# Two cross-attention layers with ternary and FP4-quantized feed-forward blocks

A Trainium2 kernel in Tile, and a series of changes to it. Each change is traced through the code, then its result is given.

The main loop runs `n` over 16 attention jobs: eight batches through `attention16`, then eight through `attention8`. Scores and value products run on the tensor engine into PSUM, the maxima and the adding of the masks on the vector engine, and the exponentials on the scalar engine. Projections, feed-forward work and weight quantization are Python generators; `fill` draws their pieces by tensor-engine time in `owed`, and `pace` draws them by vector time in `behind`. A yielded pair names those two costs in that order. Tile orders reads and writes of tiles and hands out the slots of each tag, while `pin` walks the instructions and links those of one engine in code order with `add_manual_dep`.

## The inputs

The reference program's inputs, by name, type and shape:

~~~text
x: float32 [8, 224, 512]
ctx_1024: float32 [8, 750, 512]
mask_BxSxS2_bf1: bool [8, 224, 750]
g_xattn: float32 [2]
g_ffn: float32 [2]
L0_xattn_Wq: float32 [512, 512]
L0_xattn_Wk: float32 [512, 512]
L0_xattn_Wv: float32 [512, 512]
L0_xattn_Wo: float32 [512, 512]
L0_ffn_w1: float32 [2048, 512]
L0_ffn_conv_w: float32 [2048, 1, 3]
L0_ffn_conv_b: float32 [2048]
L0_ffn_w2: float32 [512, 2048]
L1_xattn_Wq: float32 [512, 512]
L1_xattn_Wkv: float32 [512, 1024]
L1_xattn_Wo: float32 [512, 512]
L1_ffn_w_gate: float32 [1408, 512]
L1_ffn_w_up: float32 [1408, 512]
L1_ffn_w_down: float32 [512, 1408]
~~~

## The kernel

This version passes the check below. Parts that the changes do not touch are left out, as marked.

~~~python
from contextlib import ExitStack
import concourse.bass as bass
import concourse.tile as tile
from concourse import mybir
from concourse.masks import make_identity
F32 = mybir.dt.float32
BF16 = mybir.dt.bfloat16
U8 = mybir.dt.uint8
I32 = mybir.dt.int32
AF = mybir.ActivationFunctionType
ALU = mybir.AluOpType
AX = mybir.AxisListType
B, S, D = 8, 224, 512
M = 750
TP = 112
TF = 128
NF = B * S // TF
NT = S // TP
KC = D // 128
MH = M // 2
CP = 125
NKT = M // CP
# ... lines 23 to 26 left out
CW = 352
QW = 704
BLK = 16
EPS = 1e-5
ROUND = 12582912.0
EXPONENT = 0x7F800000
STEP = 1.5 * 2.0**22
DOWN = 1.0 - 2.0**-23
MASKED = 3.0e38
class Net:
    def __init__(self, ctx, tc, t, out):
        self.ctx, self.tc, self.nc, self.t, self.out = ctx, tc, tc.nc, t, out
        self.flip = 0
    def pool(self, stack, name, bufs=1, side=None, space=None):
        kw = {}
        if side is not None:
            kw["side"] = side
        if space is not None:
            kw["space"] = space
        return stack.enter_context(self.tc.tile_pool(name=name, bufs=bufs, **kw))
    def ps(self, tag, shape, dtype=F32):
        pool, bufs = (self.psum, {"m": 2, "t": 1}[tag]) if tag in "mt" else self.core[tag]
        return pool.tile(shape, dtype, tag=tag, name=f"ps_{tag}", bufs=bufs)
    def psum_pool(self, stack, **tags):
        pool = self.pool(stack, "core", space=bass.MemoryType.PSUM)
        self.core.update({tag: (pool, bufs) for tag, bufs in tags.items()})
    def evac(self, dst, src):
        self.flip ^= 1
        if self.flip:
            self.nc.scalar.copy(dst, src)
        else:
            self.nc.vector.tensor_copy(dst, src)
    def setup(self):
# ... lines 60 to 64 left out
        self.ident = c.tile([128, 128], F32, name="ident")
        make_identity(nc, self.ident)
        self.ident16 = c.tile([128, 128], BF16, name="ident16")
        nc.vector.tensor_copy(self.ident16, self.ident)
        self.pick = [c.tile([128, KC, CP], BF16, name=f"pick{n}") for n in range(2)]
        self.spread_r = c.tile([128, KC, 128], BF16, name="spread")
        for g in range(KC):
            for heads, pick in zip((16, 8), self.pick):
                one = c.tile([128, 1], F32, name="one", bufs=2)
# ... lines 74 to 76 left out
            own = c.tile([128, 2], F32, name="own", bufs=2)
# ... lines 78 to 83 left out
        self.stat = [
            [c.tile([TP, NT, 128], BF16, name=f"stat{layer}_{n}") for n in range(2)]
# ... lines 86 to 89 left out
        self.ones = c.tile([128, 128], F32, name="ones")
        nc.gpsimd.memset(self.ones, 1.0)
        self.neghalf = c.tile([128, NT], F32, name="neghalf")
        nc.gpsimd.memset(self.neghalf, -0.5)
        graw = c.tile([128, 4], F32, name="graw")
        nc.sync.dma_start(out=graw, in_=t["gates"])
        self.gate = c.tile([128, 4], F32, name="gate")
        nc.scalar.activation(self.gate, graw, AF.Tanh)
        self.cw = c.tile([128, NC0, 3], F32, name="cw")
        self.cb = c.tile([128, NC0], F32, name="cb")
# ... lines 100 to 102 left out
        self.mid = [dram.tile([S, D], F32, name=f"mid{b}") for b in range(B)]
        self.last = dram.tile([B * S, D], F32, name="last")
        self.wd = dram.tile([128, NC1, D], F32, name="wd_quantized")
        self.xp = self.pool(self.ctx, "x", side="left")
    def load_x(self, src):
        x = self.xp.tile([TP, NT, D], F32, name="x", bufs=3)
        self.nc.sync.dma_start(out=x, in_=src.rearrange("(t p) d -> p t d", p=TP))
        return x
    def store_x(self, dst, x):
        self.nc.sync.dma_start(out=dst.rearrange("(t p) d -> p t d", p=TP), in_=x)
    def norm_stats(self, x):
        nc = self.nc
        mv = self.small.tile([TP, NT, 2], F32, name="mv")
        for i in range(NT):
            st = self.small.tile([TP, 6], F32, name="st")
            nc.vector.bn_stats(st, x[:, i, :])
            nc.vector.bn_aggr(mv[:, i, :], st)
        ve = self.small.tile([TP, NT], F32, name="ve")
        nc.vector.tensor_scalar(ve, mv[:, :, 1], EPS, None, ALU.add)
        rstd = self.small.tile([TP, NT], F32, name="rstd")
        nc.gpsimd.tensor_tensor(rstd, ve, self.neghalf[:TP], ALU.pow)
        return mv, rstd
    def normed(self, pool, x, i, mv, rstd):
        xn = pool.tile([TP, D], F32, name="xn")
        self.nc.vector.tensor_scalar(
            xn, x[:, i, :], mv[:, i, 0:1], rstd[:, i : i + 1], ALU.subtract, ALU.mult
        )
        return xn
    def transposed(self, dst, src, i):
        nc = self.nc
        half = src.dtype == BF16
        pt = self.ps("t", [128, KC, TP], BF16 if half else F32)
        ident = self.ident16 if half else self.ident
        for k in range(KC):
            nc.tensor.transpose(pt[:, k, :], src[:, k * 128 : (k + 1) * 128], ident[:TP, :TP])
        nc.scalar.copy(dst[:, :, i * TP : (i + 1) * TP], pt)
    def diagonals(self, cols):
        diags = []
        for col in cols:
            diags.append(self.small.tile([TP, TP], F32, name="diag", bufs=2))
            self.nc.vector.tensor_scalar(diags[-1], self.ident[:TP, :TP], col, None, ALU.mult)
        return diags
    def spread(self, dst, diags):
        nc = self.nc
        pb = self.ps("t", [128, S])
        for i, diag in enumerate(diags):
            nc.tensor.matmul(
                pb[:, i * TP : (i + 1) * TP], lhsT=self.ones[:TP, :], rhs=diag, start=True, stop=True
            )
        nc.scalar.copy(dst, pb)
    def pin(self):
        last = {}
        for ins in list(self.nc.cur_bb.bb.instructions):
# ... lines 156 to 161 left out
            if ins.engine in last:
                self.tc.add_manual_dep(
# ... lines 164 to 171 left out
    def piece(self, queues):
# ... lines 173 to 183 left out
        return None
    def fill(self, us, *queues):
        while self.owed < us and self.piece(queues) is not None:
            pass
        self.owed = max(self.owed - us, 0)
    def pace(self, us, *queues):
        while self.behind < us and self.piece(queues) is not None:
            if self.apart:
                break
    def finish(self, queue):
        while self.piece([queue]) is not None:
            pass
        self.owed = 0
    def weight(self, name, ap):
        w = self.wpool.tile([128, KC, D], F32, name=name)
        self.nc.sync.dma_start(out=w, in_=ap.rearrange("(k p) e -> p k e", p=128))
        self.w[name] = w
    def load_ctx(self, n, c):
        ctx_b = self.t["ctx"][n % B].rearrange("(k p) m -> p k m", p=128)
        cx = self.att.tile([128, KC, MH], F32, name="cx", bufs=2)
        self.nc.sync.dma_start(out=cx, in_=ctx_b[:, :, c * MH : (c + 1) * MH])
        self.jobs.setdefault(n, {"b": n % B, "cx": []})["cx"].append(cx)
    def load_rest(self, n):
        b, job = n % B, self.jobs[n]
        job["x"] = self.load_x(self.t["x"][b] if n < B else self.mid[b])
        if n >= B:
            job["raw"] = self.load_masks(b)
    def keys(self, n, c, g):
        nc, job = self.nc, self.jobs[n]
        if "kT" not in job:
            job["kT"] = [
                self.att.tile([128, M], F32, name="kT", bufs=2 * KC) for _ in range(KC)
# ... lines 216 to 229 left out
    def queries(self, n):
# ... lines 231 to 234 left out
        xnT = pool.tile([128, KC, S], F32, name="xnT")
# ... lines 236 to 240 left out
        qT = job["qT"] = pool.tile([128, KC, S], F32, name="qT", bufs=2)
# ... lines 242 to 256 left out
    def keys_queries(self, n):
        q = self.queries(n)
        for c in range(2):
            for g in range(KC):
                yield from self.keys(n, c, g)
                if (c, g) in ((0, 0), (0, 1), (0, 3), (1, 0), (1, 1)):
                    yield next(q)
                if (c, g) == (1, 2):
                    yield from q
    def values(self, n):
        nc, job = self.nc, self.jobs[n]
        v = job["v"] = []
        for j in range(NKT):
            v.append(self.att.tile([CP, D], F32, name="v", bufs=NKT))
            c, at = divmod(j * CP, MH)
            pv = self.ps("m", [CP, D])
            for k in range(KC):
                nc.tensor.matmul(
                    pv,
                    lhsT=job["cx"][c][:, k, at : at + CP],
                    rhs=self.w["wv"][:, k, :],
                    start=k == 0,
                    stop=k == KC - 1,
                )
                if k < KC - 1:
                    yield 0.86, 0
            self.copy(v[j], pv)
            if n + 1 < 2 * B:
                if j % (NKT // 2) == NKT // 2 - 1:
                    self.load_ctx(n + 1, c)
                if j == NKT // 2 - 1:
                    self.load_rest(n + 1)
            yield 0.86, 0
# ... lines 290 to 313 left out
    def stat_rows(self, n, val):
        nc, pool = self.nc, self.att
        per, some = val.shape[2:]
        st = self.stat[n // B][n % 2]
        rows = st.rearrange("p t (h r) -> p t h r", h=per)[:, :, :, : 3 * some]
        rows = rows.rearrange("p t h (n c) -> p t h n c", c=3)
        left = val
        for part in range(3):
            piece = rows[:, :, :, :, part]
            nc.vector.tensor_copy(piece, left)
            if part < 2:
                rest = pool.tile([TP, NT, per, some], F32, name="rest", bufs=2)
                for i in range(NT):
                    nc.vector.tensor_tensor(rest[:, i], left[:, i], piece[:, i], ALU.subtract)
                left = rest
        def transposed():
            pt = self.ps("t", [128, NT, TP], BF16)
            for i in range(NT):
                nc.tensor.transpose(pt[:, i, :], st[:, i, :], self.ident16[:TP, :TP])
            sT = pool.tile([128, S], BF16, name="sT", bufs=2)
            nc.vector.tensor_copy(sT, pt.rearrange("p t q -> p (t q)"))
            return sT
        return transposed
    def weights_minus_max(self, heads, pick, sT, start):
        nc = self.nc
        for score, r, g, _, _ in heads:
            nc.tensor.matmul(
                score,
                lhsT=pick[r, g, :],
                rhs=sT[r, :].unsqueeze(1).to_broadcast([r.stop - r.start, 2, S]),
                start=start,
                stop=False,
            )
        for j in range(2):
            for score, r, _, q, k in heads:
                nc.tensor.matmul(
                    score[:, j * S : (j + 1) * S],
                    lhsT=k[r, j * CP : (j + 1) * CP],
# ... lines 352 to 355 left out
    def attention16(self, n, early, late, beside):
        nc, pool, job = self.nc, self.att, self.jobs[n]
        kT, qT = job["kT"], job["qT"]
        rows = [slice(h * 32, (h + 1) * 32) for h in range(4)]
        part = pool.tile([TP, NT, KC, 4, 2], F32, name="part")
        for g in range(KC):
            for i in range(NT):
                for c in range(2):
                    sc = self.ps("quad", [TP, 4, 512])
                    for h, r in enumerate(rows):
                        nc.tensor.matmul(
                            sc[:, h, :MH],
                            lhsT=qT[r, g, i * TP : (i + 1) * TP],
                            rhs=kT[g][r, c * MH : (c + 1) * MH],
                            start=True,
                            stop=True,
                        )
                    nc.vector.tensor_reduce(part[:, i, g, :, c], sc[:, :, :MH], AX.X, ALU.max)
                    self.behind = 0
                    if n and g > 1 and (i, c) in ((0, 1), (1, 1)):
                        self.pace(0.1, beside)
                        self.fill(3.7 if self.behind > 0.5 else 1.72, early, late)
                    else:
                        self.fill(1.72, early, late)
                        if self.behind > 0.5:
                            self.fill(0.86, early)
        val = pool.tile([TP, NT, KC, 4], F32, name="val")
        nc.vector.tensor_reduce(
            val.rearrange("p t g h -> p (t g h)"),
            part.rearrange("p t g h c -> p (t g h) c"),
            AX.X,
            ALU.max,
            negate=True,
        )
        transposed = self.stat_rows(n, val.rearrange("p t g h -> p t h g"))
        self.fill(3.3, early, late)
        self.finish(early)
        sT = transposed()
        self.fill(0.7, late)
        self.behind = 0
        aT = job["aT"] = pool.tile([128, KC, S], F32, name="aT")
        for g in range(KC):
            pa = self.ps("pa", [128, 2, S])
            for j0 in range(0, NKT, 2):
                pw = self.ps("quad", [CP, 4, 512])
                k = kT[g][:, j0 * CP : (j0 + 2) * CP]
                self.weights_minus_max(
                    [(pw[:, h, : 2 * S], r, g, qT[:, g, :], k) for h, r in enumerate(rows)],
                    self.pick[0], sT, True,
                )
                p = pool.tile([CP, 4, 2 * S], F32, name="p", bufs=2)
                nc.scalar.activation(p, pw[:, :, : 2 * S], AF.Exp)
                self.behind = max(self.behind - 5.8, 0)
                self.pace(1.5, beside)
                self.fill(2.05, late)
                self.pace(4.0 if j0 + 2 < NKT else 0.5, beside)
                self.owed = 0
                for which in range(2):
                    for j in (j0, j0 + 1):
                        for h, r in enumerate(rows):
                            col = g * 128 + h * 32
                            nc.tensor.matmul(
                                pa[r, which, :],
                                lhsT=self.ones[:CP, r] if which else job["v"][j][:, col : col + 32],
                                rhs=p[:, h, (j - j0) * S : (j - j0 + 1) * S],
                                start=j == 0 and which == 0,
                                stop=j == NKT - 1 and which == 1,
                            )
            inv = pool.tile([128, 2, S], F32, name="inv")
            nc.vector.reciprocal(inv[:, 0, :], pa[:, 1, :])
            nc.vector.tensor_tensor(aT[:, g, :], pa[:, 0, :], inv[:, 0, :], ALU.mult)
            self.behind += 2.0
        self.finish(late)
    def load_masks(self, b):
        nc, t = self.nc, self.t
        raws = []
        for i in range(NT):
            raws.append(self.att.tile([TP, M], U8, name="mraw", bufs=2))
            nc.sync.dma_start(out=raws[i], in_=t["mask"][b, i * TP : (i + 1) * TP, :])
        rawT = self.att.tile([CP, NKT, S], U8, name="mrawT")
        nc.sync.dma_start(out=rawT, in_=t["maskT"][b].rearrange("(j p) q -> p j q", p=CP))
        return raws, rawT
    def masks(self, raws, rawT):
        nc = self.nc
        masks = []
        for raw in raws:
            mb = self.att.tile([TP, 2, MH], BF16, name="mbias", bufs=2)
            nc.gpsimd.tensor_scalar(
                mb.rearrange("p c k -> p (c k)"), raw, -1.0, MASKED, ALU.add, ALU.mult
            )
            masks.append(mb)
        maskT = self.att.tile([CP, NKT, S], BF16, name="maskT")
        nc.gpsimd.tensor_scalar(maskT, rawT, -1.0, MASKED, ALU.add, ALU.mult)
        return masks, maskT
    def attention8(self, n, early, late, beside):
        self.copy = self.nc.vector.tensor_copy
        nc, pool, job = self.nc, self.att, self.jobs[n]
        kT, qT = job["kT"], job["qT"]
        rows = [slice(h * 64, (h + 1) * 64) for h in range(2)]
        masks, maskT = self.masks(*job["raw"])
        val = pool.tile([TP, NT, 2, 2, KC], F32, name="val8")
        total = pool.tile([TP, NT, 2, KC], F32, name="total")
        for g in range(KC):
            for i in range(NT):
# ... lines 460 to 469 left out
                for h in range(2):
                    src = sc[h][:, :, :MH]
                    mx = self.small.tile([TP, 1], F32, name="mx")
                    nc.vector.tensor_tensor_reduce(
                        out=src,
                        in0=src,
                        in1=masks[i],
                        scale=1.0,
                        scalar=-MASKED,
                        op0=ALU.add,
# ... lines 480 to 486 left out
                    )
                self.fill(3.85, early, late)
                if n > B + 1 or g > 1:
                    self.behind = 0
                    self.pace(0.1, beside)
        nc.vector.reciprocal(val[:, :, :, 1, :], total)
        transposed = self.stat_rows(n, val.rearrange("p t h w g -> p t h (w g)"))
        self.finish(early)
        self.copy = nc.scalar.copy
        self.fill(4.0, late)
        sT = transposed()
        self.fill(0.7, late)
        self.behind = 0
        aT = job["aT"] = pool.tile([128, KC, S], F32, name="aT")
        before = None
        def values(g, j0, p, pa, inv):
            for j in (j0, j0 + 1):
                for h, r in enumerate(rows):
                    col = g * 128 + h * 64
                    nc.tensor.matmul(
                        pa[r, g % 2, :],
                        lhsT=job["v"][j][:, col : col + 64],
                        rhs=p[:, h, (j - j0) * S : (j - j0 + 1) * S],
                        start=j == 0,
                        stop=j == NKT - 1,
                    )
            if g % 2 and j0 + 2 == NKT:
                nc.vector.tensor_tensor(aT[:, g - 1 : g + 1, :], pa, inv, ALU.mult)
        for g in range(KC):
            for j0 in range(0, NKT, 2):
                pw = self.ps("half", [CP, 2, 512])
                k = kT[g][:, j0 * CP : (j0 + 2) * CP]
                self.weights_minus_max(
                    [(pw[:, h, : 2 * S], r, g, qT[:, g, :], k) for h, r in enumerate(rows)],
                    self.pick[1], sT, True,
                )
                both = pw[:, :, : 2 * S]
                nc.vector.tensor_tensor(
                    both.rearrange("p h (j q) -> p h j q", j=2),
                    both.rearrange("p h (j q) -> p h j q", j=2),
                    maskT[:, j0 : j0 + 2, :].unsqueeze(1).to_broadcast([CP, 2, 2, S]),
                    ALU.add,
                )
                p = pool.tile([CP, 4, 2 * S], F32, name="p", bufs=2)[:, :2, :]
                nc.scalar.activation(p, both, AF.Exp)
                if n <= B + 1:
                    self.behind = max(self.behind - 3.2, 0)
                    self.pace(1.5, beside)
                elif n < 2 * B - 1:
                    self.behind = 0
                    self.pace(0.1, beside)
                self.fill({B: 2.3, 2 * B - 1: 2.4}.get(n, 1.5), late)
                if n <= B + 1:
                    self.owed = 0
                if n == 2 * B - 1:
                    self.behind = 0
                    self.pace(0.1, beside)
                if before is not None:
                    values(*before)
                if g % 2 == 0 and j0 == 0:
                    pi = self.ps("t", [128, 2, S])
                    for k in range(2):
                        nc.tensor.matmul(
                            pi[:, k, :],
                            lhsT=self.spread_r[:, g + k, :],
                            rhs=sT,
                            start=True,
                            stop=True,
                        )
                    inv = pool.tile([128, 2, S], F32, name="inv")
                    nc.vector.tensor_copy(inv, pi)
                    pa = self.ps("pa", [128, 2, S])
                before = g, j0, p, pa, inv
        self.fill(2.0, late)
        values(*before)
        self.finish(late)
    def ternary(self, stage, dst, src):
        nc = self.nc
        part = self.small.tile([128, 8], F32, name="part", bufs=2)
        pieces = []
        for i in range(8):
            pieces.append(stage.tile([128, HID0 // 2], F32, name="wst", bufs=8))
            nc.sync.dma_start(out=pieces[i], in_=src(i))
        for i in range(8):
            nc.vector.tensor_reduce(
                part[:, i : i + 1], pieces[i], AX.X, ALU.add, apply_absolute_value=True
            )
            yield 0, 1.2
        psum = self.ps("t", [128, 8])
        nc.tensor.matmul(psum, lhsT=self.ones, rhs=part, start=True, stop=True)
        tot = self.small.tile([128, 1], F32, name="wtot", bufs=2)
        nc.vector.tensor_reduce(tot, psum, AX.X, ALU.add)
        mean = stage.tile([128, 1], F32, name="wmean", bufs=2)
        nc.vector.tensor_scalar(mean, tot, 1.0 / (D * HID0), 1e-5, ALU.mult, ALU.max)
        inv = self.small.tile([128, 1], F32, name="winv", bufs=2)
        nc.vector.reciprocal(inv, mean)
        for i in range(8):
            ch = pieces[i]
            nc.vector.tensor_scalar(ch, ch, inv, 1.0, ALU.mult, ALU.min)
            nc.vector.tensor_scalar(ch, ch, -1.0, ROUND, ALU.max, ALU.add)
            nc.vector.tensor_scalar(dst(i), ch, ROUND, None, ALU.subtract)
            yield 0, 1.9
        return mean
    def ffn0_weights(self, pool, stage):
        t = self.t
        self.w1 = pool.tile([128, KC, HID0], BF16, name="w1")
        self.w2 = pool.tile([128, NC0, D], BF16, name="w2")
        w2 = self.w2.rearrange("p (i c) e -> p i (c e)", c=4)
        def piece(i):
            return i // 2, slice(i % 2 * (HID0 // 2), (i % 2 + 1) * (HID0 // 2))
        def at(m, i):
            r, cols = piece(i)
            return m[:, r, cols]
        def src(m, i):
            r, cols = piece(i)
            return t[m][r * 128 : (r + 1) * 128, cols]
# ... lines 603 to 605 left out
        self.worth1 = pool.tile([128, 1], F32, name="worth1")
        nc.vector.tensor_scalar(self.worth1, m1, 1.0 / 127.0, None, ALU.mult)
        self.worth2 = pool.tile([128, 1], F32, name="worth2")
# ... lines 609 to 611 left out
    def ffn0_setup(self, pool):
        self.hp = [pool.tile([128, 2, S + 2], F32, name=f"hp{i}") for i in range(2)]
        for h in self.hp:
            self.nc.gpsimd.memset(h, 0.0)
    def row_scales(self, most, least, worth):
        nc = self.nc
        mc = self.small.tile([TP, 1], F32, name="mc")
        nc.vector.tensor_scalar(mc, most, least, None, ALU.max)
        rc = self.small.tile([TP, 1], F32, name="rc")
        nc.vector.reciprocal(rc, mc)
        up = self.small.tile([TP, 1], F32, name="up")
        nc.vector.tensor_scalar(up, rc, 127.0, None, ALU.mult)
        down = self.small.tile([TP, 1], F32, name="down", bufs=6)
        nc.vector.tensor_tensor(down, mc, worth[:TP], ALU.mult)
        return up, down
    def ffn0(self, pool, n):
# ... lines 628 to 631 left out
        xqT = pool.tile([128, KC, S], BF16, name="xqT")
        downs, xqs = [], []
        for i in range(NT):
            xn = self.normed(pool, x, i, mv, rstd)
            most = self.small.tile([TP, 1], F32, name="most")
# ... lines 637 to 640 left out
            xqs.append(pool.tile([TP, D], BF16, name="xq", bufs=2))
# ... lines 642 to 648 left out
        bc = pool.tile([128, S], F32, name="bc")
# ... lines 650 to 652 left out
        hs = job["hs"] = pool.tile([128, NC0, S], F32, name="hs")
        mx = pool.tile([128, 2, S], F32, name="hmx")
        top = mx[:, 0, :]
        ys = {}
        def product(g):
# ... lines 658 to 670 left out
            y = ys[g] = pool.tile([128, 2, S], F32, name="y", bufs=3)
# ... lines 672 to 680 left out
        def taps(g):
            hp, y = self.hp[g % len(self.hp)], ys[g]
            for c in range(2):
                for tap, at in ((0, 0), (2, 2)):
                    nc.vector.scalar_tensor_tensor(
                        y[:, c, :],
                        hp[:, c, at : at + S],
                        self.cw[:, 2 * g + c, tap : tap + 1],
                        y[:, c, :],
                        ALU.mult,
                        ALU.add,
                    )
# ... lines 693 to 727 left out
        most = [self.small.tile([TP, 1], F32, name="most") for _ in range(NT)]
# ... lines 729 to 736 left out
        diags = self.diagonals(ups)
        yield 0.3, 2.4, True
        uc = pool.tile([128, S], F32, name="bc")
        self.spread(uc, diags)
        yield 0.4, 0, True
        hq = job["hq"] = (
            hs.rearrange("p c t -> p (c t)").bitcast(BF16).rearrange("p (c t) -> p c t", c=NC0)
        )
        for c in range(0, NC0, 4):
            part = slice(c, c + 4)
            nc.vector.tensor_tensor(
                hs[:, part, :], hs[:, part, :], uc.unsqueeze(1).to_broadcast([128, 4, S]), ALU.mult
            )
            nc.vector.tensor_scalar(
                hq[:, part, :S], hs[:, part, :], ROUND, -ROUND, ALU.add, ALU.add
            )
            yield 0, 1.7
    def ffn0_out(self, n, banks="t"):
        nc, job = self.nc, self.jobs[n]
        x, hq = job["x"], job["hq"]
        for i in range(NT):
            po = self.ps(banks[i % len(banks)], [TP, D])
            for c in range(NC0):
                nc.tensor.matmul(
                    po,
                    lhsT=hq[:, c, i * TP : (i + 1) * TP],
# ... lines 763 to 765 left out
                )
                if c % 4 == 3 and c < NC0 - 1:
                    yield 0.86, 0
            xi = x[:, i, :]
            nc.vector.scalar_tensor_tensor(xi, po, job["downs"][i], xi, ALU.mult, ALU.add)
            yield 0.86, 0.9
        self.store_x(self.mid[job["b"]], x)
    def fp4(self, *args):
        for _ in self.fp4_steps(*args):
            pass
    def fp4_steps(self, pool, dst, src, n, bufs=1):
        nc = self.nc
        rows, nb = src.shape[0], n // BLK
        def new(name, width):
            if isinstance(pool, dict):
                return pool[name]
            most = D if n <= D else QW
            full = most * width // n
            return pool.tile([rows, full], F32, name=f"{name}{most}", bufs=bufs)[:, :width]
        def blocks(ap):
            return ap.rearrange("p (b k) -> p b k", k=BLK)
        def wide(ap):
            return ap.unsqueeze(2).to_broadcast([rows, nb, BLK])
        most, scale, inv = (new(f"q_{x}", nb) for x in ("most", "scale", "inv"))
        nc.vector.tensor_reduce(most, blocks(src), AX.X, ALU.max, apply_absolute_value=True)
        nc.vector.tensor_scalar(scale, most, 1.0 / 6.0, 1e-12, ALU.mult, ALU.max)
        nc.vector.reciprocal(inv, scale)
        yield 0, 1.0
        a, e = new("q_a", n), new("q_e", n)
        nc.vector.scalar_tensor_tensor(
            blocks(a), blocks(src), DOWN, wide(inv), ALU.mult, ALU.mult
        )
        nc.vector.tensor_scalar(
            e.bitcast(I32), a.bitcast(I32), EXPONENT, None, ALU.bitwise_and
        )
        yield 0, 1.1
        nc.vector.tensor_scalar(e, e, 1.0, STEP, ALU.max, ALU.mult)
        nc.vector.tensor_tensor(a, a, e, ALU.add)
        nc.vector.tensor_tensor(a, a, e, ALU.subtract)
        nc.gpsimd.tensor_tensor(blocks(dst), blocks(a), wide(scale), ALU.mult)
        yield 0, 1.6
    def fp4_weights(self, work, puts):
# ... lines 808 to 814 left out
        def load(n):
            _, src, r, c0, width = pieces[n]
            raw = work.tile([128, D], F32, name="wraw", bufs=2)[:, :width]
            nc.sync.dma_start(out=raw, in_=src[r * 128 : (r + 1) * 128, c0 : c0 + width])
            return raw
        def transposed(n, q):
            put, _, r, c0, width = pieces[n]
            nk = width // 128
            pt = self.ps("t", [128, nk, 128])
            for k in range(nk):
                nc.tensor.transpose(pt[:, k, :], q[:, k * 128 : (k + 1) * 128], self.ident)
            put(pt, c0 // 128, r)
        raw = load(0)
        for n in range(len(pieces)):
            ahead = load(n + 1) if n + 1 < len(pieces) else None
            q = work.tile([128, D], F32, name="wq4", bufs=2)[:, : pieces[n][-1]]
# ... lines 831 to 836 left out
    def kept(self, dst):
        def put(pt, k, r):
            self.evac(dst[:, k : k + pt.shape[1], r * 128 : (r + 1) * 128], pt)
        return put
    def sent(self, work, dst):
        def put(pt, k, r):
            nk = pt.shape[1]
            some = work.tile([128, 4, 128], F32, name="wsome", bufs=2)
            self.evac(some[:, :nk, :], pt)
            self.nc.sync.dma_start(
                out=dst[:, k : k + nk, r * 128 : (r + 1) * 128], in_=some[:, :nk, :]
            )
        return put
    def ffn1_in(self, work, f, x, xn, xqT, bufs):
        nc = self.nc
        nc.sync.dma_start(out=x, in_=self.last[f * TF : (f + 1) * TF, :])
        st = self.small.tile([TF, 6], F32, name="st1")
        nc.vector.bn_stats(st, x)
        mv = self.small.tile([TF, 2], F32, name="mv1")
        nc.vector.bn_aggr(mv, st)
        ve = self.small.tile([TF, 1], F32, name="ve1")
        nc.vector.tensor_scalar(ve, mv[:, 1:2], EPS, None, ALU.add)
        rstd = self.small.tile([TF, 1], F32, name="rstd1")
        nc.gpsimd.tensor_tensor(rstd, ve, self.neghalf[:, 0:1], ALU.pow)
        yield 0, 1.2
        nc.vector.tensor_scalar(xn, x, mv[:, 0:1], rstd, ALU.subtract, ALU.mult)
        yield 0, 0.6
        yield from self.fp4_steps(work, xn, xn, D, bufs)
        pt = self.ps("t", [128, KC, TF])
        for k in range(KC):
            nc.tensor.transpose(pt[:, k, :], xn[:, k * 128 : (k + 1) * 128], self.ident)
        self.evac(xqT, pt)
        yield 0.45, 0
    def ffn1_hidden(self, xqT, h, gate, banks):
        nc = self.nc
        for c0 in range(0, HID1, CW):
            pg, pu = banks()
            for ps, wt in ((pg, self.wg), (pu, self.wu)):
                for k in range(KC):
                    nc.tensor.matmul(
                        ps[:, :CW],
                        lhsT=xqT[:, k, :],
                        rhs=wt[:, k, c0 : c0 + CW],
                        start=k == 0,
                        stop=k == KC - 1,
                    )
                    if ps is pg or k < KC - 1:
                        yield 0.6, 0
            th = gate()
            nc.scalar.activation(th, pg[:, :CW], AF.Tanh, scale=0.5)
            nc.vector.scalar_tensor_tensor(th, th, 1.0, pg[:, :CW], ALU.add, ALU.mult)
            nc.vector.scalar_tensor_tensor(
                h[:, c0 : c0 + CW], th, 0.5, pu[:, :CW], ALU.mult, ALU.mult
            )
            yield 0.6, 1.2
    def ffn1_out(self, pool, f, x, h, wd):
        nc = self.nc
        hqT = pool.tile([128, NC1, TF], F32, name="hqT", bufs=2)
        for k0 in range(0, NC1, 4):
            nk = min(4, NC1 - k0)
            pt = self.ps("th", [128, nk, TF])
            for k in range(k0, k0 + nk):
                nc.tensor.transpose(pt[:, k - k0, :], h[:, k * 128 : (k + 1) * 128], self.ident)
            self.evac(hqT[:, k0 : k0 + nk, :], pt)
        po = self.ps("m", [TF, D])
        for k in range(NC1):
            nc.tensor.matmul(
                po, lhsT=hqT[:, k, :], rhs=wd[:, k, :], start=k == 0, stop=k == NC1 - 1
            )
        y = pool.tile([TF, D], F32, name="yout", bufs=2)
        nc.vector.scalar_tensor_tensor(y, po, self.gate[:, 3:4], x, ALU.mult, ALU.add)
        nc.sync.dma_start(out=self.out[f * TF : (f + 1) * TF, :], in_=y)
    def ffn1_first(self):
        some = self.wpool.tile([128, KC, D], F32, name="wk")
        flat = self.wpool.tile([128, KC * D], F32, name="wq")
        self.head = {
            "x": [some[:, i, :] for i in range(3)],
            "xn": some[:, 3, :],
            "h": [flat[:, :HID1]],
            "xqT": flat[:, HID1 : HID1 + D].rearrange("p (k t) -> p k t", k=KC),
        }
        h = self.head
        work = {"q_a": h["x"][2], "q_e": flat[:, HID1 : HID1 + D]}
        for i, name in enumerate(("q_most", "q_scale", "q_inv")):
            at = HID1 + D + i * (D // BLK)
            work[name] = flat[:, at : at + D // BLK]
        yield from self.ffn1_in(work, 0, h["x"][0], h["xn"], h["xqT"], 1)
    def ffn1_head(self, work, beside):
        h = self.head
        flat = self.wpool.tile([128, KC * D], F32, name="wv")
        h["h"].append(flat[:, :HID1])
        room = self.att.tile([128, KC, MH], F32, name="cx", bufs=2)
        room = room.rearrange("p k m -> p (k m)")
        at, there = 0, {}
        for name, width in (("a", D), ("e", D), ("most", D // BLK), ("scale", D // BLK), ("inv", D // BLK)):
            there[f"q_{name}"] = room[:, at : at + width]
            at += width
        def quantized(h):
            for c0 in range(0, HID1, D):
                part = h[:, c0 : min(c0 + D, HID1)]
                yield from self.fp4_steps(work, part, part, part.shape[1])
        for f in range(2):
            ahead = self.ffn1_in(there, f + 1, h["x"][f + 1], h["xn"], h["xqT"], 1)
            for i, cost in enumerate(
                self.ffn1_hidden(
                    h["xqT"],
                    h["h"][f],
                    lambda: flat[:, HID1 : HID1 + CW],
                    lambda: [self.ps("m", [TF, CW]) for _ in range(2)],
                )
            ):
                yield cost
                if i % 5 == 2 and i < 25:
                    yield next(ahead)
            yield from ahead
            if f == 0:
                beside.append(quantized(h["h"][f]))
    def ffn1(self, pool, wd):
        def quantized(h):
            for c0 in range(0, HID1, QW):
                self.fp4(pool, h[:, c0 : c0 + QW], h[:, c0 : c0 + QW], QW, 2)
        def banks():
            ps = self.ps("big", [TF, 2, 512])
            return ps[:, 0, :], ps[:, 1, :]
        x, h, xqT = self.head["x"], self.head["h"], self.head["xqT"]
        waiting = [(0, x[0], h[0]), (1, x[1], h[1])]
        x = x[2]
        quantized(h[1])
        for f in range(2, NF):
            h = pool.tile([TF, HID1], F32, name="h", bufs=3)
            for _ in self.ffn1_hidden(
                xqT, h, lambda: pool.tile([TF, CW], F32, name="gth", bufs=2), banks
# ... lines 969 to 971 left out
            if f + 1 < NF:
                x = pool.tile([TF, D], F32, name="xf", bufs=5)
                xn = pool.tile([TF, D], F32, name="xn1", bufs=2)
                xqT = pool.tile([128, KC, TF], F32, name="xqT1", bufs=2)
                for _ in self.ffn1_in(pool, f + 1, x, xn, xqT, 2):
                    pass
            quantized(h)
# ... lines 979 to 981 left out
    def run(self):
        t = self.t
        self.setup()
        self.owed, self.behind, self.jobs, self.w = 0, 0, {}, {}
        self.copy = self.nc.scalar.copy
        right, w0 = ExitStack(), ExitStack()
        self.wpool = self.pool(self.ctx, "attw", side="right")
        self.att = self.pool(right, "att", side="right")
        self.psum_pool(right, pa=1)
        banks = ExitStack()
        self.psum_pool(banks, quad=1)
# ... lines 993 to 1007 left out
        for name in ("wq", "wv", "wo"):
            self.weight(name, sources[0][name])
        beside = [self.ffn0_weights(w0pool, self.pool(stage_stack, "stage", side="left"))]
        self.finish([self.keys(0, 0, g) for g in range(KC)] + [self.queries(0), self.keys(0, 1, 0)])
        prep = ExitStack()
        def last_weights():
            w0.close()
            w1pool = self.pool(self.ctx, "ffn1w", side="left")
            self.wg = w1pool.tile([128, KC, HID1], F32, name="wg")
            self.wu = w1pool.tile([128, KC, HID1], F32, name="wu")
            self.ppool = self.pool(prep, "prep", side="left")
            yield from self.fp4_weights(
                self.ppool,
                (
                    (self.kept(self.wg), t["w_gate"], HID1, D),
                    (self.kept(self.wu), t["w_up"], HID1, D),
                    (self.sent(self.ppool, self.wd), t["w_down"], D, HID1),
                ),
            )
        for n in range(2 * B):
            early, late = [self.values(n)], []
            if n == 0:
                early = [self.keys(0, 1, g) for g in range(1, KC)] + early
            if n:
                early.insert(0, self.project_out(n - 1))
            if 2 <= n <= B:
                early.insert(0, self.ffn0_out(n - 2, ("t", "pa")))
            if n + 1 == B:
                self.weight("wk", sources[1]["wk"])
# ... lines 1037 to 1045 left out
            if 1 <= n <= B:
                beside.append(self.ffn0(f0pool, n - 1))
            if n == B:
                beside += [self.ffn0_out(B - 1), last_weights()]
            if n + 1 < 2 * B:
                late.append(self.keys_queries(n + 1))
            else:
                beside.insert(0, self.ffn1_first())
                late.append(self.ffn1_head(self.ppool, beside))
            (self.attention16 if n < B else self.attention8)(n, early, late, beside)
            if n == B:
                self.weight("wo", sources[1]["wo"])
            if n < B:
                self.finish(beside)
        self.finish(beside)
        self.finish([self.project_out(2 * B - 1)])
        self.pin()
# ... lines 1063 to 1065 left out
        with ExitStack() as last:
            self.psum_pool(last, big=2, th=1)
            wdpool = self.pool(last, "ffn1d", side="left")
            wd = wdpool.tile([128, NC1, D], F32, name="wd")
# ... lines 1070 to 1091 left out
):
    import numpy as np
    import concourse.bacc as bacc
    from concourse.bass_utils import run_bass_kernel_spmd
    def laid(a):
        return np.ascontiguousarray(a)
# ... lines 1098 to 1123 left out
    t = {
        name: nc.dram_tensor(
# ... lines 1126 to 1129 left out
    out = nc.dram_tensor("out_0", (B * S, D), F32, kind="ExternalOutput").ap()
# ... lines 1131 to 1135 left out
~~~

## The check

Each version is built for the chip and then run in the instruction-level simulator with its race detector on. The run must end, and the outputs must be finite and agree with the reference within bounds. A version can fail by a data race (a PSUM bank conflict among them), a semaphore race, a deadlock, NaN or inf, wrong values, a read of memory that it has not written, or a refusal by the build. The simulator fills memory that was never written with NaN and refuses most reads of bytes that still belong to an earlier tile. Tile gives a tile its slot at its first write; tiles of one tag take their slots in the order in which the code first writes them, while other ready work may be reordered; a deadlock over slots is found when the kernel is built.

## Change 1, to the kernel above

~~~diff
--- before.py
+++ after.py
@@ -536,8 +536,6 @@
                     self.behind = 0
                     self.pace(0.1, beside)
                 self.fill({B: 2.3, 2 * B - 1: 2.4}.get(n, 1.5), late)
-                if n <= B + 1:
-                    self.owed = 0
                 if n == 2 * B - 1:
                     self.behind = 0
                     self.pace(0.1, beside)
~~~

The change removes the reset of `self.owed` after `self.fill` in `attention8` for `n <= B + 1`, so surplus cost carries into the next `fill`. Two things are to be checked: whether `self.finish(late)` emits every remaining piece of `keys_queries(n + 1)` before its `kT` and `qT` are read, and whether each tag "t" tile a piece writes can be released before `pi` takes that slot.

`fill` draws pieces `while self.owed < us` and then keeps `max(self.owed - us, 0)`. Without the reset, a surplus only makes later fills of `n` 8 and 9 draw fewer `late` pieces. What remains goes through `self.fill(2.0, late)` and `self.finish(late)`, which loops until `piece` returns `None` and sets `self.owed = 0`. The statement `kT, qT = job["kT"], job["qT"]` of the next job stands behind that drain. The `kT` tag has `2 * KC`, eight, slots and `qT` has two, so both jobs fit.

`pi` is written by two matmuls and read by `nc.vector.tensor_copy(inv, pi)` with no piece between. `transposed` and `spread` end with `nc.scalar.copy` from their tag "t" tile inside one piece. `ffn0_out` keeps `po` on "t" across `yield 0.86, 0`, but those pieces add nothing to `behind`. `pace` therefore goes on to `yield 0.86, 0.9`, which follows the last read of `po`. These tiles are released by instructions ahead of `pi` in code order, whatever the number of pieces drawn.

Verdict: it passes the check.

Result: the version passed the check.

## Change 2, on top of change 1

This one passes the check and is taken as given; a later change starts from it.

~~~diff
--- before.py
+++ after.py
@@ -923,18 +923,13 @@
         h = self.head
         flat = self.wpool.tile([128, KC * D], F32, name="wv")
         h["h"].append(flat[:, :HID1])
-        room = self.att.tile([128, KC, MH], F32, name="cx", bufs=2)
-        room = room.rearrange("p k m -> p (k m)")
-        at, there = 0, {}
-        for name, width in (("a", D), ("e", D), ("most", D // BLK), ("scale", D // BLK), ("inv", D // BLK)):
-            there[f"q_{name}"] = room[:, at : at + width]
-            at += width
         def quantized(h):
             for c0 in range(0, HID1, D):
                 part = h[:, c0 : min(c0 + D, HID1)]
-                yield from self.fp4_steps(work, part, part, part.shape[1])
+                self.fp4(work, part, part, part.shape[1])
+                yield 0, 4.0
         for f in range(2):
-            ahead = self.ffn1_in(there, f + 1, h["x"][f + 1], h["xn"], h["xqT"], 1)
+            ahead = self.ffn1_in(work, f + 1, h["x"][f + 1], h["xn"], h["xqT"], 1)
             for i, cost in enumerate(
                 self.ffn1_hidden(
                     h["xqT"],
@@ -944,7 +939,7 @@
                 )
             ):
                 yield cost
-                if i % 5 == 2 and i < 25:
+                if i % 8 == 7 and i < 16:
                     yield next(ahead)
             yield from ahead
             if f == 0:
~~~

## Change 3, to the kernel above

This one passes the check and is taken as given; a later change starts from it.

~~~diff
--- before.py
+++ after.py
@@ -371,14 +371,12 @@
                             stop=True,
                         )
                     nc.vector.tensor_reduce(part[:, i, g, :, c], sc[:, :, :MH], AX.X, ALU.max)
-                    self.behind = 0
                     if n and g > 1 and (i, c) in ((0, 1), (1, 1)):
+                        self.behind = 0
                         self.pace(0.1, beside)
-                        self.fill(3.7 if self.behind > 0.5 else 1.72, early, late)
+                        self.fill(4.3, early)
                     else:
-                        self.fill(1.72, early, late)
-                        if self.behind > 0.5:
-                            self.fill(0.86, early)
+                        self.fill(1.72, early)
         val = pool.tile([TP, NT, KC, 4], F32, name="val")
         nc.vector.tensor_reduce(
             val.rearrange("p t g h -> p (t g h)"),
@@ -388,7 +386,7 @@
             negate=True,
         )
         transposed = self.stat_rows(n, val.rearrange("p t g h -> p t h g"))
-        self.fill(3.3, early, late)
+        self.fill(3.9, early, late)
         self.finish(early)
         sT = transposed()
         self.fill(0.7, late)
@@ -408,7 +406,7 @@
                 self.behind = max(self.behind - 5.8, 0)
                 self.pace(1.5, beside)
                 self.fill(2.05, late)
-                self.pace(4.0 if j0 + 2 < NKT else 0.5, beside)
+                self.pace(4.0, beside)
                 self.owed = 0
                 for which in range(2):
                     for j in (j0, j0 + 1):
~~~

## Change 4, on top of change 3

~~~diff
--- before.py
+++ after.py
@@ -534,8 +534,6 @@
                     self.behind = 0
                     self.pace(0.1, beside)
                 self.fill({B: 2.3, 2 * B - 1: 2.4}.get(n, 1.5), late)
-                if n <= B + 1:
-                    self.owed = 0
                 if n == 2 * B - 1:
                     self.behind = 0
                     self.pace(0.1, beside)
~~~

The change stops `attention8` from zeroing `self.owed` after each `fill` of `late` when `n <= B + 1`. Two things are to be checked: whether the shifted `late` and `beside` pieces still release every tag "t" and "m" tile that `pi` or a later piece waits for, and whether `self.finish(late)` still completes `job["kT"]` and `job["qT"]` before the next `attention8` reads them.

Tag "t" has one slot. In the weight loop `pi` is filled by two matmuls and emptied by `nc.vector.tensor_copy(inv, pi)` with no piece between. `transposed` and `spread` copy their "t" tile out before they return. `ffn0_out` leaves `po` open at `yield 0.86, 0`, but such a piece adds nothing to `behind`, so `pace` draws on to `yield 0.86, 0.9`, after `po` is read. Tag "m" has two slots. `values(n)`, which keeps `pv` open over several yields, is in `early`, and `self.finish(early)` precedes the loop. The loop itself writes "half", "pa" and "t", so it never waits for an "m" tile that a `late` piece has open.

`owed` is only a budget: a carried surplus makes the next `fill` draw fewer `late` pieces for `n` 8 and 9. After the last `values(*before)`, `self.finish(late)` calls `piece` until it returns `None` and zeroes `owed`. All writes of `job["kT"]` and `job["qT"]` are thus emitted before the next `attention8` takes them, and the eight `kT` slots hold both jobs.

Verdict: it passes the check.

Result: the version passed the check.

## Change 5, on top of change 2

~~~diff
--- before.py
+++ after.py
@@ -513,6 +513,14 @@
             if g % 2 and j0 + 2 == NKT:
                 nc.vector.tensor_tensor(aT[:, g - 1 : g + 1, :], pa, inv, ALU.mult)
         for g in range(KC):
+            if g % 2 == 0:
+                pi = self.ps("t", [128, 2, S])
+                for k in range(2):
+                    nc.tensor.matmul(
+                        pi[:, k, :], lhsT=self.spread_r[:, g + k, :], rhs=sT, start=True, stop=True
+                    )
+                invs = pool.tile([128, 2, S], F32, name="inv")
+                nc.vector.tensor_copy(invs, pi)
             for j0 in range(0, NKT, 2):
                 pw = self.ps("half", [CP, 2, 512])
                 k = kT[g][:, j0 * CP : (j0 + 2) * CP]
@@ -542,18 +550,7 @@
                 if before is not None:
                     values(*before)
                 if g % 2 == 0 and j0 == 0:
-                    pi = self.ps("t", [128, 2, S])
-                    for k in range(2):
-                        nc.tensor.matmul(
-                            pi[:, k, :],
-                            lhsT=self.spread_r[:, g + k, :],
-                            rhs=sT,
-                            start=True,
-                            stop=True,
-                        )
-                    inv = pool.tile([128, 2, S], F32, name="inv")
-                    nc.vector.tensor_copy(inv, pi)
-                    pa = self.ps("pa", [128, 2, S])
+                    pa, inv = self.ps("pa", [128, 2, S]), invs
                 before = g, j0, p, pa, inv
         self.fill(2.0, late)
         values(*before)
@@ -775,8 +772,6 @@
         nc = self.nc
         rows, nb = src.shape[0], n // BLK
         def new(name, width):
-            if isinstance(pool, dict):
-                return pool[name]
             most = D if n <= D else QW
             full = most * width // n
             return pool.tile([rows, full], F32, name=f"{name}{most}", bufs=bufs)[:, :width]
@@ -904,7 +899,7 @@
         y = pool.tile([TF, D], F32, name="yout", bufs=2)
         nc.vector.scalar_tensor_tensor(y, po, self.gate[:, 3:4], x, ALU.mult, ALU.add)
         nc.sync.dma_start(out=self.out[f * TF : (f + 1) * TF, :], in_=y)
-    def ffn1_first(self):
+    def ffn1_first(self, work):
         some = self.wpool.tile([128, KC, D], F32, name="wk")
         flat = self.wpool.tile([128, KC * D], F32, name="wq")
         self.head = {
@@ -914,10 +909,6 @@
             "xqT": flat[:, HID1 : HID1 + D].rearrange("p (k t) -> p k t", k=KC),
         }
         h = self.head
-        work = {"q_a": h["x"][2], "q_e": flat[:, HID1 : HID1 + D]}
-        for i, name in enumerate(("q_most", "q_scale", "q_inv")):
-            at = HID1 + D + i * (D // BLK)
-            work[name] = flat[:, at : at + D // BLK]
         yield from self.ffn1_in(work, 0, h["x"][0], h["xn"], h["xqT"], 1)
     def ffn1_head(self, work, beside):
         h = self.head
@@ -926,8 +917,7 @@
         def quantized(h):
             for c0 in range(0, HID1, D):
                 part = h[:, c0 : min(c0 + D, HID1)]
-                self.fp4(work, part, part, part.shape[1])
-                yield 0, 4.0
+                yield from self.fp4_steps(work, part, part, part.shape[1])
         for f in range(2):
             ahead = self.ffn1_in(work, f + 1, h["x"][f + 1], h["xn"], h["xqT"], 1)
             for i, cost in enumerate(
@@ -939,7 +929,7 @@
                 )
             ):
                 yield cost
-                if i % 8 == 7 and i < 16:
+                if i % 5 == 2 and i < 25:
                     yield next(ahead)
             yield from ahead
             if f == 0:
@@ -1043,7 +1033,7 @@
             if n + 1 < 2 * B:
                 late.append(self.keys_queries(n + 1))
             else:
-                beside.insert(0, self.ffn1_first())
+                beside.insert(0, self.ffn1_first(self.ppool))
                 late.append(self.ffn1_head(self.ppool, beside))
             (self.attention16 if n < B else self.attention8)(n, early, late, beside)
             if n == B:
~~~

The change computes `invs` at the head of each even `g`, replacing the later computation, and gives `ffn1_first`, `ahead` and a stepwise `quantized` scratch from one pool. Two things are to be checked: whether interleaved `fp4_steps` pieces first write the single-buffered `q_*` tags in an order that releases every slot, and whether `invs` at `g == 2` gets the "inv" slot that `values(*before)` still reads.

`fp4_steps` holds its one `q_scale` slot from its first step to the gpsimd multiply of its third. `ahead` steps at `i` 12, 17 and 22 of `f == 1`, with paces of `beside` between. A stepwise `quantized` then interleaves, and its vector instructions and those of `ahead` wait on each other in the order `pin` fixes. That is a fault, but `ffn1_head` runs only at `n == 2 * B - 1`.

`invs` is met earlier, at `n == B`. Its tag "inv" has one slot in `att`. The tile of `g == 0` is read by `nc.vector.tensor_tensor(aT[:, g - 1 : g + 1, :], pa, inv, ALU.mult)` for `g == 1`, `j0 == 4`, and `before` defers that call into `g == 2`, `j0 == 0`. At the head of `g == 2`, `nc.vector.tensor_copy(invs, pi)` stands before it. The copy waits for the slot, the slot for the multiply, and the multiply, on the same engine, for the copy through `pin`.

`pi` keeps the only "t" slot meanwhile, so later "t" writers wait as well, and the build deadlocks there.

Verdict: it deadlocks.

Result: the version deadlocked.

~~~text
DeadlockException: Deadlock detected!
Tile mrawT_8642 (needed by I-8643, InstDMACopy from kernel.py::436) is waiting for a slot of tag 'mrawT' (without tag= or offset=, a tile's tag is its name) of pool 'att' (bufs=1); all of that tag's slots are held by mrawT_7995.
Tile maskT_8526 (needed by I-8527, InstTensorScalarPtr from kernel.py::448) is waiting for a slot of tag 'maskT' (without tag= or offset=, a tile's tag is its name) of pool 'att' (bufs=1); all of that tag's slots are held by maskT_7788.
Tile x_8636 (needed by I-8637, InstDMACopy from kernel.py::109) is waiting for a slot of tag 'x' (without tag= or offset=, a tile's tag is its name) of pool 'x' (bufs=3); all of that tag's slots are held by x_5990, x_6958, x_7989.
[cut]
~~~
